# A change to a kernel

A Trainium2 kernel in raw Bass. Each change is traced through the code before it is run; then its result is given, and at the end why.

## The inputs

From the reference program:

~~~python
kernel_name = 'mk_adj_preln_d2_adj_r2_49934f'
_drawn_inputs = setup_inputs
def setup_inputs(seed: int=0):
    np.random.seed(seed)
    _w = jnp.asarray
    def _rec_inputs():
        import jax
        import jax.numpy as jnp
        _gk = jax.random.key(seed)
        x = -0.0006008 + 1.001 * jax.random.normal(jax.random.fold_in(_gk, 1), (4096, 128), jnp.float32)
        _a = jax.random.bernoulli(jax.random.fold_in(_gk, 2), 0.000488281, (4096, 4096))
        adj = _a.astype(jnp.int32)
        return (x, adj)
    x, adj = _rec_inputs()
    def _L0_gnn_setup():
        import jax, jax.numpy as jnp
        import numpy as np
        N, D_IN, D_OUT = (5000, 128, 128)
        key = jax.random.key(seed)
        k1, k2, k3, k4 = jax.random.split(key, 4)
        def xavier(k, shape, gain=1.414):
            fan_in, fan_out = (shape[0], shape[1])
            bound = gain * np.sqrt(6.0 / (fan_in + fan_out))
            return jax.random.uniform(k, shape, jnp.float32, -bound, bound)
        return {'input': jax.random.normal(k1, (N, D_IN), jnp.float32), 'adj': jax.random.randint(k2, (N, N), 0, 2, jnp.int32), 'M': N, 'W': xavier(k3, (D_IN, D_OUT)), 'b': jnp.zeros((D_OUT,), jnp.float32), 'a': xavier(k4, (D_OUT, 1))}
    _L0_gnn_all = _L0_gnn_setup()
    _L0_gnn_in = {k: v for k, v in _L0_gnn_all.items() if k in ('W', 'b', 'a')}
    del _L0_gnn_all
    def _L1_gnn_setup():
        import jax, jax.numpy as jnp
        import numpy as np
        KEEP_RATIO = 0.5
        TEMP = 1.0
        NEG_BIG = -9000000000000000.0
        N_NODE = 4096
        FEA_DIM = 128
        HID_DIM = 128
        key = jax.random.key(seed)
        ks = jax.random.split(key, 7)
        features = jax.random.normal(ks[0], (N_NODE, FEA_DIM), dtype=jnp.float32)
        adj = jax.random.randint(ks[1], (N_NODE, N_NODE), 0, 2, dtype=jnp.int32)
        W1 = jax.random.normal(ks[2], (HID_DIM, FEA_DIM), dtype=jnp.float32) * 0.001
        b1 = jax.random.normal(ks[3], (HID_DIM,), dtype=jnp.float32) * 0.001
        W2 = jax.random.normal(ks[4], (HID_DIM, FEA_DIM), dtype=jnp.float32) * 0.001
        Ww = jax.random.normal(ks[5], (1, HID_DIM), dtype=jnp.float32) * 0.001
        bw = jax.random.normal(ks[6], (1,), dtype=jnp.float32) * 0.001
        return {'features': features, 'adj': adj, 'W1': W1, 'b1': b1, 'W2': W2, 'Ww': Ww, 'bw': bw}
    _L1_gnn_all = _L1_gnn_setup()
    _L1_gnn_in = {k: v for k, v in _L1_gnn_all.items() if k in ('W1', 'b1', 'W2', 'Ww', 'bw')}
    del _L1_gnn_all
    return {'x': x, 'adj': adj, 'L0_gnn_W': _L0_gnn_in['W'], 'L0_gnn_b': _L0_gnn_in['b'], 'L0_gnn_a': _L0_gnn_in['a'], 'L1_gnn_W1': _L1_gnn_in['W1'], 'L1_gnn_b1': _L1_gnn_in['b1'], 'L1_gnn_W2': _L1_gnn_in['W2'], 'L1_gnn_Ww': _L1_gnn_in['Ww'], 'L1_gnn_bw': _L1_gnn_in['bw']}
def setup_inputs(seed=0):
    import zlib
    import numpy as np
    out = dict(_drawn_inputs(seed))
    spreads = {'L0_gnn_b': (0.0, 0.651)}
    factors = {'L1_gnn_W2': 175.775, 'L1_gnn_Ww': 182.468, 'L1_gnn_W1': 64.0, 'L1_gnn_b1': 64.0}
    for name, (base, spread) in spreads.items():
        noise = np.random.default_rng([zlib.crc32(name.encode()), seed]).standard_normal(out[name].shape)
        drawn = base * np.exp(spread * noise) if base else spread * noise
        out[name] = jnp.asarray(drawn.astype(out[name].dtype))
    for name, factor in factors.items():
        out[name] = (out[name] * factor).astype(out[name].dtype)
    return out
~~~

## The kernel

This version passes the check below. Lines that stand in the diff are not repeated here, as marked.

~~~python
from contextlib import ExitStack
import concourse.bass as bass
from concourse import mybir
P = 128
N = 4096
D = 128
JB = N // P
GI = 512
GT = GI // P
NG = N // GI
CJ = 4
NCHUNK = NG * JB // CJ
UNITS = JB // CJ
FLIGHT = 16
AHEAD = 2
RING = 8
E1 = D + 1
LN_EPS = 1e-5
NORM_MAX = float(D) ** 0.5
SPAN = 64.0
G_SCALE = (64.0, 1024.0)
TINY = 1e-37
F32 = mybir.dt.float32
F16 = mybir.dt.float16
BF16 = mybir.dt.bfloat16
I32 = mybir.dt.int32
U8 = mybir.dt.uint8
ALU = mybir.AluOpType
ACT = mybir.ActivationFunctionType
AX_X = mybir.AxisListType.X
RMAX = bass.bass_isa.ReduceOp.max
RADD = bass.bass_isa.ReduceOp.add
EXP_BITS = 0x7F800000
MANT_BITS = 0x007FFFFF
ONE_BITS = 0x3F800000
DVE_SLOTS = ((0, 3, 6), (0, 1, 3, 4, 6))
DVE_PER_GROUP = tuple(len(s) * JB // RING for s in DVE_SLOTS)
ACT_PER_GROUP = tuple(JB - n for n in DVE_PER_GROUP)
def scaled_count(layer, jb, of_dve):
    return sum(1 for j in range(jb + 1) if (j % RING in DVE_SLOTS[layer]) == of_dve)
def gat2_kernel(nc, x, adj_chunks, w0, b0, a0, w1, b1, w2, ww, bw, out):
    x_tiles = x.rearrange("(t p) d -> p t d", p=P)
    out_tiles = out.rearrange("(t p) d -> p t d", p=P)
    with ExitStack() as ctx:
        def sb(name, shape, dt):
            return ctx.enter_context(nc.sbuf_tensor(name, shape, dt))
        def sem(name):
            return ctx.enter_context(nc.semaphore(name))
        mask = sb("mask", [P, NG, JB * GI], U8)
        rows = sb("rows", [P, JB, D], F32)
        gmat = [sb(f"gmat{n}", [P, JB, 2 * E1], F16) for n in range(2)]
        ring = sb("ring", [P, RING, GI], BF16)
        h_sb = sb("h_sb", [P, 2, GT, D], F32)
        hT_sb = sb("hT_sb", [P, GI], F32)
        thT_sb = sb("thT_sb", [P, GI], F32)
# ... lines 56 to 61 stand in the diff
        a1 = sb("a1", [P, 2], F32)
        b0col = sb("b0col", [P, 1], F32)
        wwcol = sb("wwcol", [P, 1], F32)
        bwcol = sb("bwcol", [P, 1], F32)
        uv = sb("uv", [P, 2 * D + 1], F32)
        absw = sb("absw", [P, 2], F32)
        allw = sb("allw", [P, 2], F32)
        wexp = sb("wexp", [P, 2], F32)
        nrm = sb("nrm", [P, 4], F32)
        negc = sb("negc", [P, 1], F32)
        stats = sb("stats", [P, JB, 6], F32)
# ... lines 73 to 78 stand in the diff
        pow2 = [sb(f"pow2{n}", [P, JB], F32) for n in range(2)]
        frac = sb("frac", [P, JB], F32)
        gfrac = sb("gfrac", [P, JB], F32)
        rden = sb("rden", [P, 2, GT], F32)
        vdot = sb("vdot", [P, JB], F32)
        udot = sb("udot", [P, 4, JB], F32)
# ... lines 85 to 92 stand in the diff
        scaled_act = sem("scaled_act")
        blocks_done = sem("blocks_done")
        acc_free = sem("acc_free")
        consts_ready = sem("consts_ready")
        absw_ready = sem("absw_ready")
        allw_ready = sem("allw_ready")
        wwb_ready = sem("wwb_ready")
        uv_summed = sem("uv_summed")
        uv_ready = sem("uv_ready")
        nrm_ready = sem("nrm_ready")
        nrm_root = sem("nrm_root")
        negc_ready = sem("negc_ready")
        w0n_ready = sem("w0n_ready")
        var_ready = sem("var_ready")
        rstd_ready = sem("rstd_ready")
        nbias_ready = sem("nbias_ready")
# ... lines 109 to 115 stand in the diff
        pow2_ready = sem("pow2_ready")
        fg_ready = sem("fg_ready")
        hi_ready = sem("hi_ready")
        lo_ready = sem("lo_ready")
        h2_ready = sem("h2_ready")
        vdot_ready = sem("vdot_ready")
        u_ready = sem("u_ready")
        rho_ready = sem("rho_ready")
        out_ready = sem("out_ready")
        out_landed = [sem(f"out_landed{n}") for n in range(2)]
        dve_step = sem("dve_step")
        pool_step = sem("pool_step")
        block = ctx.enter_context(nc.Block())
        @block.sync
        def _(sp):
            for q in range(4):
                sp.dma_start(rows[:, 8 * q:8 * q + 8, :], x_tiles[:, 8 * q:8 * q + 8, :]).then_inc(x_landed[q], 16)
            for g in range(NG):
                sp.wait_ge(out_ready, GT * (g + 1))
                sp.dma_start(out_tiles[:, GT * g:GT * g + GT, :], sums[:, g % 2, :, 0:D]).then_inc(out_landed[g % 2], 16)
            for n in range(2):
                sp.wait_ge(out_landed[n], 16 * NG // 2)
        @block.gpsimd
        def _(pool):
            step = [0]
            def link(ins):
                step[0] += 1
# ... lines 143 to 170 stand in the diff
                cols = slice(GT * g, GT * g + GT)
                pool.wait_ge(var_ready, 5 + g)
                pool.tensor_tensor(rstd[:, cols], veps[:, cols], minus_half[:, cols], ALU.pow).then_inc(rstd_ready, 1)
            def row_shift(g):
                cols = slice(GT * g, GT * g + GT)
                pool.wait_ge(uv_ready, 1)
                pool.wait_ge(h2_ready, GT * (g + 1))
                link(pool.tensor_tensor(uprod[:], h_sb[:, g % 2, :, :],
                                        uv[:, D:2 * D].rearrange("p (o d) -> p o d", o=1).to_broadcast([P, GT, D]),
                                        ALU.mult))
                w = D // 2
                while w > 1:
                    link(pool.tensor_tensor(uprod[:, :, 0:w], uprod[:, :, 0:w], uprod[:, :, w:2 * w], ALU.add))
                    w //= 2
                link(pool.tensor_tensor(udot[:, 0, cols], uprod[:, :, 0], uprod[:, :, 1], ALU.add))
                link(pool.tensor_scalar(udot[:, 1, cols], udot[:, 0, cols], uv[:, 2 * D:2 * D + 1], bwcol[:, 0:1],
                                        ALU.add, ALU.add))
                pool.wait_ge(negc_ready, 1)
                link(pool.tensor_scalar(udot[:, 2, cols], udot[:, 1, cols], negc[:, 0:1], None, ALU.subtract))
                link(pool.tensor_tensor(udot[:, 3, cols], udot[:, 1, cols], udot[:, 2, cols], ALU.subtract))
                pool.tensor_scalar(udot[:, 3, cols], udot[:, 3, cols], negc[:, 0:1], None,
                                   ALU.subtract).then_inc(u_ready, 1)
            for g in range(NG):
                norm_rows(g)
                if g + 1 + AHEAD < NG:
                    load_adjacency(g + 1 + AHEAD)
                row_shift(g)
        def scaled_waits(eng, layer, g, jb):
            n = (layer * NG + g) * JB + jb
            if layer == 0:
                c = g * UNITS + jb // CJ
                eng.wait_ge(adj_landed[c % FLIGHT], 16 * (c // FLIGHT + 1))
            eng.wait_ge(blocks_done, n + 1)
        @block.scalar
# ... lines 205 to 216 stand in the diff
                act.wait_ge(nbias_ready, b // 2 + 1)
                for t in range(GT):
                    r = GT * b + t
# ... lines 220 to 229 stand in the diff
                act.activation(gmat[layer][:, GT * b:GT * b + GT, 0:E1], fg[:], ACT.Copy).then_inc(hi_ready, 1)
            def scale(layer, g, jbs):
                for jb in jbs:
                    if jb % RING in DVE_SLOTS[layer]:
                        continue
                    act.wait_ge(pow2_ready, layer * NG + jb // GT + 1)
                    scaled_waits(act, layer, g, jb)
                    act.activation(ring[:, jb % RING, :], mask[:, g, jb * GI:(jb + 1) * GI], ACT.Copy,
                                   scale=pow2[layer][:, jb:jb + 1]).then_inc(scaled_act, 1)
            def make_h2(g, n):
                act.wait_ge(nbias_ready, 5 + g)
                for t in range(GT):
                    r = GT * g + t
                    act.activation(h_sb[:, g % 2, t, :], rows[:, r, :], ACT.Relu, bias=nbias[:, r:r + 1],
                                   scale=rstd[:, r:r + 1]).then_inc(h2_ready, 1)
            make_h(0)
# ... lines 246 to 265 stand in the diff
                    act.wait_ge(turned, UNITS)
                    make_h2(g, g)
                if s == 5:
                    act.wait_ge(negc_ready, 1)
                    act.wait_ge(vdot_ready, GT * (g + 1))
                    act.activation(wgt[1][:, GT * g:GT * g + GT], vdot[:, GT * g:GT * g + GT], ACT.Exp,
                                   bias=negc[:, 0:1]).then_inc(wgt_ready, 1)
                if s == 6:
                    make_hi(UNITS + g)
                if s == 7 and g >= 1:
                    make_rho(g - 1)
            def make_rho(g):
                act.wait_ge(u_ready, g + 1)
                act.activation(rho[:, GT * g:GT * g + GT], udot[:, 3, GT * g:GT * g + GT],
                               ACT.Exp).then_inc(rho_ready, 1)
            def layer1_rows(g, s):
                if s == 1:
                    if g >= 2:
                        act.wait_ge(out_ready, GT * (g - 1))
                    else:
# ... lines 286 to 297 stand in the diff
                    make_rho(NG - 1)
            layer1_rows(NG - 1, 1)
        @block.vector
        def _(dve):
            step = [0]
            def mark(ins):
                step[0] += 1
                ins.then_inc(dve_step, 1)
            def settle():
                dve.wait_ge(dve_step, step[0])
            def link(ins):
                mark(ins)
                settle()
            dve.memset(nrm[:], 0.0).then_inc(acc_free, 2)
            def x_stats(q):
                dve.wait_ge(x_landed[q], 16)
                for r in range(8 * q, 8 * q + 8):
                    mark(dve.bn_stats(stats[:, r, :], rows[:, r, :]))
                settle()
                for r in range(8 * q, 8 * q + 8):
                    mark(dve.bn_aggr(meanvar[:, r, :], stats[:, r, :]))
                settle()
                cols = slice(8 * q, 8 * q + 8)
                dve.tensor_scalar(veps[:, cols], meanvar[:, cols, 1], LN_EPS, None, ALU.add).then_inc(var_ready, 1)
            def x_bias(q):
                cols = slice(8 * q, 8 * q + 8)
# ... lines 324 to 358 stand in the diff
                link(dve.tensor_scalar(frac[:, cols].bitcast(I32), w[:, cols].bitcast(I32), MANT_BITS, ONE_BITS,
                                       ALU.bitwise_and, ALU.bitwise_or))
                link(dve.tensor_scalar(gfrac[:, cols], frac[:, cols], G_SCALE[layer], None, ALU.mult))
                if n >= 1:
                    dve.wait_ge(hi_ready, n)
                    dve.wait_ge(lo_ready, n)
# ... lines 365 to 372 stand in the diff
                dve.tensor_tensor(fg[:, :, 0:D], g, f.to_broadcast([P, GT, D]), ALU.mult).then_inc(fg_ready, 1)
            def make_lo(n):
                layer, b = n // NG, n % NG
                dve.wait_ge(hi_ready, n + 1)
                tiles = gmat[layer][:, GT * b:GT * b + GT, :]
                dve.tensor_tensor(tiles[:, :, E1:2 * E1], fg[:], tiles[:, :, 0:E1], ALU.subtract).then_inc(lo_ready, 1)
            def scale(layer, g, jbs):
                for jb in jbs:
                    if jb % RING not in DVE_SLOTS[layer]:
                        continue
                    dve.wait_ge(pow2_ready, layer * NG + jb // GT + 1)
                    scaled_waits(dve, layer, g, jb)
                    dve.tensor_scalar(ring[:, jb % RING, :], mask[:, g, jb * GI:(jb + 1) * GI],
                                      pow2[layer][:, jb:jb + 1], None, ALU.mult).then_inc(scaled_dve, 1)
            def centre():
                dve.wait_ge(nrm_root, 1)
                link(dve.tensor_tensor(nrm[:, 0:1], nrm[:, 3:4], nrm[:, 2:3], ALU.subtract))
                dve.tensor_scalar(negc[:], nrm[:, 0:1], 0.5 * NORM_MAX, None, ALU.mult).then_inc(negc_ready, 1)
            def collect(n):
                dve.wait_ge(blocks_done, RING + JB * (n + 1))
                if n >= NG + 2:
                    dve.wait_ge(out_landed[n % 2], 16 * ((n - NG) // 2))
                b = 4 * (n % 2)
                dve.tensor_reduce(sums[:, n % 2, :, :],
                                  acc[:, b:b + GT, 0:2 * E1].rearrange("p t (h e) -> p t e h", h=2), AX_X,
                                  ALU.add).then_inc(acc_free, 1)
                dve.wait_ge(acc_free, 2 + n + 1)
# ... lines 400 to 415 stand in the diff
                    settle()
                    for r in range(GT * g, GT * g + GT):
# ... lines 418 to 424 stand in the diff
                if s == 4:
                    dve.wait_ge(h2_ready, GT * (g + 1))
                    for t in range(GT):
                        r = GT * g + t
# ... lines 429 to 437 stand in the diff
                rd = rden[:, g % 2, :]
                if s == 1:
                    cols = slice(GT * g, GT * g + GT)
                    collect(n)
                    den = sums[:, n % 2, :, D]
                    link(dve.tensor_scalar(hcoef[:], den, 0.0, -0.5, ALU.is_gt, ALU.mult))
                    link(dve.tensor_scalar(hcoef[:], hcoef[:], 1.0, None, ALU.add))
                    dve.wait_ge(rho_ready, g + 1)
                    link(dve.tensor_tensor(rd, den, rho[:, cols], ALU.mult))
                    link(dve.tensor_scalar(rd, rd, TINY, None, ALU.max))
# ... lines 448 to 491 stand in the diff
            def products(layer, g, jbs, half):
                for jb in jbs:
                    of_dve = jb % RING in DVE_SLOTS[layer]
                    per = (DVE_PER_GROUP if of_dve else ACT_PER_GROUP)
                    base = 0 if layer == 0 else NG * per[0]
                    pe.wait_ge(scaled_dve if of_dve else scaled_act,
                               g * per[layer] + (base + scaled_count(layer, jb, of_dve)))
                    for t in range(GT):
                        mm = pe.matmul(acc[:, bass.ds(half + t, 1), 0:2 * E1].rearrange("p o e -> p (o e)"),
                                       ring[:, jb % RING, t * P:(t + 1) * P], gmat[layer][:, jb, :],
                                       start=(jb == 0), stop=(jb == JB - 1))
                    mm.then_inc(blocks_done, 1)
# ... lines 504 to 549 stand in the diff
            for jb in range(JB):
                if jb % GT == 0:
                    parts_ready(UNITS + jb // GT)
                products(1, 0, [jb], 0)
            with pe.Fori(1, NG) as g:
                pe.wait_ge(acc_free, g + (NG + 1))
                products(1, g, range(JB), pe.snap((g % 2) * GT))
def kernel(x, adj, L0_gnn_W, L0_gnn_b, L0_gnn_a, L1_gnn_W1, L1_gnn_b1, L1_gnn_W2, L1_gnn_Ww, L1_gnn_bw):
    import numpy as np
    import concourse.bacc as bacc
    from concourse.bass_utils import run_bass_kernel_spmd
    a = np.asarray(adj).reshape(NG, GI, JB // CJ, CJ, P).transpose(0, 2, 4, 3, 1)
    arrays = {
        "x": np.asarray(x),
        "adj_chunks": np.ascontiguousarray(a).reshape(NCHUNK, P, CJ * GI),
        "w0": np.asarray(L0_gnn_W),
        "b0": np.asarray(L0_gnn_b).reshape(D, 1),
        "a0": np.asarray(L0_gnn_a),
        "w1": np.asarray(L1_gnn_W1),
        "b1": np.asarray(L1_gnn_b1).reshape(D, 1),
        "w2": np.asarray(L1_gnn_W2),
        "ww": np.asarray(L1_gnn_Ww).reshape(D, 1),
        "bw": np.asarray(L1_gnn_bw).reshape(1, 1),
    }
    nc = bacc.Bacc("TRN2", target_bir_lowering=False, num_devices=1)
    args = [nc.dram_tensor(f"in_{k}", v.shape, mybir.dt.from_np(v.dtype), kind="ExternalInput").ap()
            for k, v in arrays.items()]
    out = nc.dram_tensor("out", (N, D), F32, kind="ExternalOutput").ap()
    gat2_kernel(nc, *args, out)
    r = run_bass_kernel_spmd(nc, [{f"in_{k}": v for k, v in arrays.items()}], core_ids=[0])
    return r.results[0]["out"]
~~~

## The check

Each version is built for the chip and then run in the instruction-level simulator with its race detector on. The run must end, and the outputs must be finite and agree with the reference within bounds. A version can fail by a data race, a semaphore race, a deadlock, NaN or inf, wrong values, a read of memory that it has not written, or a refusal by the build. The simulator fills memory that was never written with NaN and refuses most reads of bytes that still belong to an earlier tile. The race detector takes semaphore waits and drains, with what follows from them, as order. Queue order serves between TensorE's matmuls and transposes, except in the row-tile case below; on another engine it does not order a compute instruction's write after an earlier compute instruction's read, whatever the distance. It also counts as data races, when nothing orders them, two engines on one PSUM bank and 32-partition quadrant, reads included; two matmuls from different row tiles of one tiling mode into one bank and quadrant; and two Pool instructions in which different Q7 cores both read or both write the same 16 partitions, the cores being counted from each operand's start partition. A wait on an engine's compute instruction covers its earlier compute instructions. Most reads of SBUF or PSUM bytes last written under another tensor's name are refused, padding included.

## Change 1, to the kernel above

~~~diff
--- before.py
+++ after.py
@@ -56,6 +56,7 @@
         fg = sb("fg", [P, GT, E1], F32)
         sums = sb("sums", [P, 2, GT, E1], F32)
         uprod = sb("uprod", [P, GT, D], F32)
+        hT = [hT_sb[:], uprod[:].rearrange("p t d -> p (t d)")]
         early = gmat[1][:].rearrange("p j e -> p (j e)").bitcast(F32)
         ident, w0_sb, w0n, ones, wwb = (early[:, n * P:(n + 1) * P] for n in range(5))
         w2w1b1 = early[:, 5 * P:5 * P + 2 * D + 1]
@@ -73,6 +74,7 @@
         meanvar = sb("meanvar", [P, JB, 2], F32)
         veps = sb("veps", [P, JB], F32)
         minus_half = sb("minus_half", [P, JB], F32)
+        half = sb("half", [P, 2], F32)
         rstd = sb("rstd", [P, JB], F32)
         nbias = sb("nbias", [P, JB], F32)
         wgt = [sb(f"wgt{n}", [P, JB], F32) for n in range(2)]
@@ -85,8 +87,11 @@
         rho = sb("rho", [P, JB], F32)
         hcoef = sb("hcoef", [P, GT], F32)
         acc = ctx.enter_context(nc.psum_tensor("acc", [P, 8, GI], F32))
-        pT, pZ, pI, pE = (acc[:, 4 + n, :] for n in range(4))
+        pT, pZ, pI = (acc[:, n:n + 2, :] for n in (0, 2, 4))
+        pE = acc[:, 6, 0:4 * GT].rearrange("p (b t k) -> p b t k", b=2, k=2)
+        pUV = acc[:, 7, 0:2 * D + 1]
         w_landed = sem("w_landed")
+        w1_landed = sem("w1_landed")
         x_landed = [sem(f"x_landed{n}") for n in range(4)]
         adj_landed = [sem(f"adj_landed{n}") for n in range(FLIGHT)]
         scaled_dve = sem("scaled_dve")
@@ -109,7 +114,8 @@
         h_ready = sem("h_ready")
         turned = sem("turned")
         hT_ready = sem("hT_ready")
-        zi_done = sem("zi_done")
+        z_done = sem("z_done")
+        i_done = sem("i_done")
         th_ready = sem("th_ready")
         e_done = sem("e_done")
         wgt_ready = sem("wgt_ready")
@@ -143,28 +149,35 @@
                 ins.then_inc(pool_step, 1)
                 pool.wait_ge(pool_step, step[0])
             def load_adjacency(g):
-                for c in range(UNITS * g, UNITS * (g + 1)):
+                load_chunks(range(UNITS * g, UNITS * (g + 1)))
+            def load_chunks(chunks):
+                for c in chunks:
                     if c >= FLIGHT:
                         pool.wait_ge(adj_landed[c % FLIGHT], 16 * (c // FLIGHT))
-                    u = c % UNITS
+                    g, u = c // UNITS, c % UNITS
                     pool.dma_start(mask[:, g, u * CJ * GI:(u + 1) * CJ * GI],
                                    adj_chunks[c]).then_inc(adj_landed[c % FLIGHT], 16)
+            def norm_x(q):
+                cols = slice(8 * q, 8 * q + 8)
+                pool.wait_ge(var_ready, q + 1)
+                pool.tensor_tensor(rstd[:, cols], veps[:, cols], minus_half[:, cols], ALU.pow).then_inc(rstd_ready, 1)
+            pool.memset(half[:], 0.5)
             pool.memset(minus_half[:], -0.5)
             pool.memset(ones, 1.0)
             link(pool.memset(ident, 0.0))
             link(pool.affine_select(out=ident, in_=ident, compare_op=ALU.not_equal, fill=1.0, base=0,
                                     pattern=[[-1, P]], channel_multiplier=1))
             pool.memset(a1[:, 1:2], 1.0).then_inc(consts_ready, 1)
+            norm_x(0)
             pool.wait_ge(absw_ready, 2)
             pool.partition_all_reduce(allw[:, 0:1], absw[:, 0:1], P, RMAX).then_inc(allw_ready, 1)
             pool.partition_all_reduce(allw[:, 1:2], absw[:, 1:2], P, RADD).then_inc(allw_ready, 1)
-            load_adjacency(0)
-            def norm_x(q):
-                cols = slice(8 * q, 8 * q + 8)
-                pool.wait_ge(var_ready, q + 1)
-                pool.tensor_tensor(rstd[:, cols], veps[:, cols], minus_half[:, cols], ALU.pow).then_inc(rstd_ready, 1)
-            for q in range(4):
+            for q in range(1, 4):
+                load_chunks(range(2 * q - 2, 2 * q))
                 norm_x(q)
+            load_chunks(range(6, UNITS))
+            pool.wait_ge(nrm_ready, 2)
+            pool.tensor_tensor(nrm[:, 2:4], nrm[:, 0:2], half[:], ALU.pow).then_inc(nrm_root, 1)
             for g in range(1, 1 + AHEAD):
                 load_adjacency(g)
             def norm_rows(g):
@@ -205,12 +218,12 @@
         def _(act):
             act.dma_start(w0_sb, w0).then_inc(w_landed, 16)
             act.dma_start(a1[:, 0:1], a0).then_inc(w_landed, 16)
-            act.dma_start(b0col[:], b0).then_inc(w_landed, 16)
-            act.dma_start(w2w1b1[:, 0:D], w2).then_inc(w_landed, 16)
-            act.dma_start(w2w1b1[:, D:2 * D], w1).then_inc(w_landed, 16)
-            act.dma_start(w2w1b1[:, 2 * D:2 * D + 1], b1).then_inc(w_landed, 16)
-            act.dma_start(wwcol[:], ww).then_inc(w_landed, 16)
-            act.dma_start(bwcol[:], bw.to_broadcast([P, 1])).then_inc(w_landed, 16)
+            act.dma_start(b0col[:], b0).then_inc(w1_landed, 16)
+            act.dma_start(w2w1b1[:, 0:D], w2).then_inc(w1_landed, 16)
+            act.dma_start(w2w1b1[:, D:2 * D], w1).then_inc(w1_landed, 16)
+            act.dma_start(w2w1b1[:, 2 * D:2 * D + 1], b1).then_inc(w1_landed, 16)
+            act.dma_start(wwcol[:], ww).then_inc(w1_landed, 16)
+            act.dma_start(bwcol[:], bw.to_broadcast([P, 1])).then_inc(w1_landed, 16)
             def make_h(b):
                 if b >= 2:
                     act.wait_ge(turned, b - 1)
@@ -220,10 +233,10 @@
                     act.activation(h_sb[:, b % 2, t, :], rows[:, r, :], ACT.Relu, bias=nbias[:, r:r + 1],
                                    scale=rstd[:, r:r + 1]).then_inc(h_ready, 1)
             def make_tanh(b):
-                act.wait_ge(zi_done, b + 1)
+                act.wait_ge(z_done, b + 1)
                 if b >= 1:
                     act.wait_ge(e_done, b)
-                act.activation(thT_sb[:], pZ, ACT.Tanh, bias=b0col[:, 0:1], scale=wexp[:, 0:1]).then_inc(th_ready, 1)
+                act.activation(thT_sb[:], pZ[:, b % 2, :], ACT.Tanh, bias=b0col[:, 0:1], scale=wexp[:, 0:1]).then_inc(th_ready, 1)
             def make_hi(n):
                 layer, b = n // NG, n % NG
                 act.wait_ge(fg_ready, n + 1)
@@ -246,20 +259,16 @@
             for it in range(UNITS + 2):
                 if it + 1 < UNITS:
                     make_h(it + 1)
-                if 1 <= it <= UNITS:
-                    make_hi(it - 1)
-                if it >= 2:
-                    scale(0, 0, range(GT * (it - 2), GT * (it - 1)))
                 if it < UNITS:
                     make_tanh(it)
-                if it < UNITS:
-                    act.wait_ge(e_done, it + 1)
-                    act.activation(wgt[0][:, GT * it:GT * it + GT],
-                                   pE.rearrange("p (c k) -> p c k", k=2)[:, 0:GT, 0], ACT.Exp).then_inc(wgt_ready, 1)
-            act.wait_ge(nrm_ready, 2)
-            act.activation(nrm[:, 2:4], nrm[:, 0:2], ACT.Sqrt).then_inc(nrm_root, 1)
+                if 1 <= it <= UNITS:
+                    b = it - 1
+                    act.wait_ge(e_done, b + 1)
+                    act.activation(wgt[0][:, GT * b:GT * b + GT], pE[:, b % 2, :, 0], ACT.Exp).then_inc(wgt_ready, 1)
+                if it >= 2:
+                    make_hi(it - 2)
             def layer0_rows(g, s):
-                if s == 3:
+                if s == 4:
                     if g >= 2:
                         act.wait_ge(u_ready, g - 1)
                         act.wait_ge(fg_ready, UNITS + g - 1)
@@ -286,12 +295,12 @@
                         act.wait_ge(u_ready, NG)
                         act.wait_ge(fg_ready, 2 * UNITS)
                     make_h2(g, NG + g)
-            for n in range(1, 2 * NG):
+            for n in range(2 * NG):
                 layer, g = n // NG, n % NG
                 for s in range(UNITS):
-                    if n <= NG:
+                    if 1 <= n <= NG:
                         layer0_rows(n - 1, s)
-                    else:
+                    elif n > NG:
                         layer1_rows(n - 1 - NG, s)
                     scale(layer, g, range(GT * s, GT * s + GT))
                 if n == NG:
@@ -324,35 +333,24 @@
                 dve.wait_ge(rstd_ready, q + 1)
                 dve.scalar_tensor_tensor(out=nbias[:, cols], in0=meanvar[:, cols, 0], scalar=-1.0, in1=rstd[:, cols],
                                          op0=ALU.mult, op1=ALU.mult).then_inc(nbias_ready, 1)
-            dve.wait_ge(w_landed, 16 * 8)
+            x_stats(0)
+            dve.wait_ge(w_landed, 16 * 2)
             dve.tensor_reduce(absw[:, 0:1], w0_sb, AX_X, ALU.max, apply_absolute_value=True).then_inc(absw_ready, 1)
             dve.tensor_reduce(absw[:, 1:2], a1[:, 0:1], AX_X, ALU.max, apply_absolute_value=True).then_inc(absw_ready, 1)
-            dve.wait_ge(consts_ready, 1)
-            dve.tensor_scalar(wwb, ones, wwcol[:, 0:1], None, ALU.mult).then_inc(wwb_ready, 1)
-            x_stats(0)
+            x_bias(0)
             dve.wait_ge(allw_ready, 2)
             link(dve.tensor_scalar(wexp[:, 0:1].bitcast(I32), allw[:, 0:1].bitcast(I32), EXP_BITS, None,
                                    ALU.bitwise_and))
             link(dve.tensor_scalar(wexp[:, 1:2].bitcast(I32), wexp[:, 0:1].bitcast(I32), -1.0, float(254 << 23),
                                    ALU.mult, ALU.add))
             dve.tensor_scalar(w0n, w0_sb, wexp[:, 1:2], None, ALU.mult).then_inc(w0n_ready, 1)
-            x_bias(0)
-            dve.wait_ge(uv_summed, 1)
-            dve.tensor_copy(uv[:], acc[:, 0, 0:2 * D + 1]).then_inc(uv_ready, 1)
-            dve.wait_ge(uv_ready, 1)
-            link(dve.tensor_scalar(uprod[:, 0, :], uv[:, 0:D], 0.0, None, ALU.max))
-            link(dve.tensor_scalar(uprod[:, 1, :], uv[:, 0:D], 0.0, None, ALU.min))
-            dve.tensor_tensor_reduce(uprod[:, 2, :], uprod[:, 0, :], uprod[:, 0, :], 1.0, 0.0, ALU.mult, ALU.add,
-                                     nrm[:, 0:1]).then_inc(nrm_ready, 1)
-            dve.tensor_tensor_reduce(uprod[:, 3, :], uprod[:, 1, :], uprod[:, 1, :], 1.0, 0.0, ALU.mult, ALU.add,
-                                     nrm[:, 1:2]).then_inc(nrm_ready, 1)
             def weigh(n):
                 layer, b = n // NG, n % NG
                 cols = slice(GT * b, GT * b + GT)
                 w = wgt[layer]
                 dve.wait_ge(wgt_ready, n + 1)
                 if layer == 0:
-                    link(dve.scalar_tensor_tensor(out=w[:, cols], in0=pE.rearrange("p (c k) -> p c k", k=2)[:, 0:GT, 1],
+                    link(dve.scalar_tensor_tensor(out=w[:, cols], in0=pE[:, b % 2, :, 1],
                                                   scalar=0.0, in1=w[:, cols], op0=ALU.not_equal, op1=ALU.mult))
                 dve.tensor_scalar(pow2[layer][:, cols].bitcast(I32), w[:, cols].bitcast(I32), EXP_BITS, None,
                                   ALU.bitwise_and).then_inc(pow2_ready, 1)
@@ -365,8 +363,8 @@
                 f = gfrac[:, cols].rearrange("p (t o) -> p t o", o=1)
                 mark(dve.tensor_copy(fg[:, :, D:E1], f))
                 if layer == 0:
-                    dve.wait_ge(zi_done, b + 1)
-                    g = pI.rearrange("p (t d) -> p t d", t=GT)
+                    dve.wait_ge(i_done, b + 1)
+                    g = pI[:, b % 2, :].rearrange("p (t d) -> p t d", t=GT)
                 else:
                     g = h_sb[:, b % 2, :, :]
                 settle()
@@ -400,16 +398,16 @@
             def layer0_rows(g, s):
                 cols = slice(GT * g, GT * g + GT)
                 rd = rden[:, g % 2, :]
-                if s == 0:
+                if s == 1:
                     collect(g)
                     link(dve.tensor_scalar(rd, sums[:, g % 2, :, D], TINY, None, ALU.max))
                     link(dve.reciprocal(rd, rd))
                     link(dve.tensor_scalar(rd, rd, wexp[:, 0:1], None, ALU.mult))
+                if s == 2:
                     for t in range(GT):
                         mark(dve.scalar_tensor_tensor(out=rows[:, GT * g + t, :], in0=sums[:, g % 2, t, 0:D],
                                                       scalar=rden[:, g % 2, t:t + 1], in1=rows[:, GT * g + t, :],
                                                       op0=ALU.mult, op1=ALU.add))
-                if s == 1:
                     settle()
                     for r in range(GT * g, GT * g + GT):
                         mark(dve.bn_stats(stats[:, r, :], rows[:, r, :]))
@@ -418,7 +416,7 @@
                         mark(dve.bn_aggr(meanvar[:, r, :], stats[:, r, :]))
                     settle()
                     dve.tensor_scalar(veps[:, cols], meanvar[:, cols, 1], LN_EPS, None, ALU.add).then_inc(var_ready, 1)
-                if s == 2:
+                if s == 3:
                     dve.wait_ge(rstd_ready, 5 + g)
                     dve.scalar_tensor_tensor(out=nbias[:, cols], in0=meanvar[:, cols, 0], scalar=-1.0,
                                              in1=rstd[:, cols], op0=ALU.mult, op1=ALU.mult).then_inc(nbias_ready, 1)
@@ -429,9 +427,9 @@
                         dve.tensor_tensor_reduce(hT_sb[:, t * D:(t + 1) * D], h_sb[:, g % 2, t, :], uv[:, 0:D], 1.0, 0.0, ALU.mult,
                                                  ALU.add, vdot[:, r:r + 1]).then_inc(vdot_ready, 1)
                     dve.wait_ge(vdot_ready, GT * (g + 1))
+                if s == 5:
+                    weigh(UNITS + g)
                 if s == 6:
-                    weigh(UNITS + g)
-                if s == 7:
                     make_lo(UNITS + g)
             def layer1_rows(g, s):
                 n = NG + g
@@ -448,44 +446,61 @@
                     link(dve.reciprocal(rd, rd))
                     link(dve.scalar_tensor_tensor(out=rd, in0=rd, scalar=0.5, in1=rho[:, cols], op0=ALU.mult,
                                                   op1=ALU.mult))
+                if s == 2:
                     for t in range(GT):
                         mark(dve.scalar_tensor_tensor(out=sums[:, n % 2, t, 0:D], in0=sums[:, n % 2, t, 0:D],
                                                       scalar=rden[:, g % 2, t:t + 1], in1=rows[:, GT * g + t, :],
                                                       op0=ALU.mult, op1=ALU.add))
-                if s == 2:
                     settle()
+                if s == 3:
                     dve.wait_ge(h2_ready, GT * (NG + g + 1))
                     for t in range(GT):
                         dve.scalar_tensor_tensor(out=sums[:, n % 2, t, 0:D], in0=h_sb[:, g % 2, t, :],
                                                  scalar=hcoef[:, t:t + 1], in1=sums[:, n % 2, t, 0:D],
                                                  op0=ALU.mult, op1=ALU.add).then_inc(out_ready, 1)
+            def spread_ww():
+                dve.wait_ge(consts_ready, 1)
+                dve.wait_ge(w1_landed, 16 * 6)
+                dve.tensor_scalar(wwb, ones, wwcol[:, 0:1], None, ALU.mult).then_inc(wwb_ready, 1)
+            def weight_norms():
+                dve.wait_ge(uv_summed, 1)
+                dve.tensor_copy(uv[:], pUV).then_inc(uv_ready, 1)
+                dve.wait_ge(uv_ready, 1)
+                link(dve.tensor_scalar(uprod[:, 0, :], uv[:, 0:D], 0.0, None, ALU.max))
+                link(dve.tensor_scalar(uprod[:, 1, :], uv[:, 0:D], 0.0, None, ALU.min))
+                dve.tensor_tensor_reduce(uprod[:, 2, :], uprod[:, 0, :], uprod[:, 0, :], 1.0, 0.0, ALU.mult, ALU.add,
+                                         nrm[:, 0:1]).then_inc(nrm_ready, 1)
+                dve.tensor_tensor_reduce(uprod[:, 3, :], uprod[:, 1, :], uprod[:, 1, :], 1.0, 0.0, ALU.mult, ALU.add,
+                                         nrm[:, 1:2]).then_inc(nrm_ready, 1)
             for it in range(UNITS + 2):
-                if 1 <= it <= UNITS:
-                    weigh(it - 1)
                 if it < UNITS:
                     dve.wait_ge(turned, it + 1)
-                    if it >= 1:
-                        dve.wait_ge(zi_done, it)
-                    dve.tensor_copy(hT_sb[:], pT).then_inc(hT_ready, 1)
-                if it in (0, 2, 4):
-                    x_stats(it // 2 + 1)
-                if 1 <= it <= UNITS:
-                    make_lo(it - 1)
-                if it in (0, 2, 4):
-                    x_bias(it // 2 + 1)
+                    if it >= 2:
+                        dve.wait_ge(i_done, it - 1)
+                    dve.tensor_copy(hT[it % 2], pT[:, it % 2, :]).then_inc(hT_ready, 1)
+                if it in (0, 1, 3):
+                    x_stats((it + 3) // 2)
                 if it >= 2:
-                    scale(0, 0, range(GT * (it - 2), GT * (it - 1)))
-            centre()
-            for n in range(1, 2 * NG):
+                    weigh(it - 2)
+                if it in (0, 1, 3):
+                    x_bias((it + 3) // 2)
+                if it >= 2:
+                    make_lo(it - 2)
+                if it == 2:
+                    spread_ww()
+            weight_norms()
+            for n in range(2 * NG):
                 layer, g = n // NG, n % NG
                 for s in range(UNITS):
-                    if n <= NG:
+                    scale(layer, g, range(GT * s, GT * s + GT))
+                    if 1 <= n <= NG:
                         layer0_rows(n - 1, s)
-                    else:
+                    elif n > NG:
                         layer1_rows(n - 1 - NG, s)
-                    scale(layer, g, range(GT * s, GT * s + GT))
-            layer1_rows(NG - 1, 1)
-            layer1_rows(NG - 1, 2)
+                    if n == 0 and s == 4:
+                        centre()
+            for s in range(UNITS):
+                layer1_rows(NG - 1, s)
         @block.tensor
         def _(pe):
             pe.nop().then_inc(blocks_done, RING)
@@ -504,46 +519,44 @@
             def parts_ready(n):
                 pe.wait_ge(hi_ready, n + 1)
                 pe.wait_ge(lo_ready, n + 1)
-            pe.wait_ge(wwb_ready, 1)
-            pe.matmul(acc[:, 0, 0:2 * D + 1], wwb, w2w1b1, start=True, stop=True).then_inc(uv_summed, 1)
+            def transposes(b):
+                pe.wait_ge(h_ready, GT * (b + 1))
+                if b >= 2:
+                    pe.wait_ge(hT_ready, b - 1)
+                for t in range(GT):
+                    mm = pe.transpose(pT[:, b % 2, t * P:(t + 1) * P], h_sb[:, b % 2, t, :], ident)
+                mm.then_inc(turned, 1)
+            pe.wait_ge(consts_ready, 1)
+            transposes(0)
             pe.wait_ge(w0n_ready, 1)
-            pe.wait_ge(consts_ready, 1)
-            for it in range(UNITS + 2):
-                b = it - 2
-                if it < UNITS:
-                    pe.wait_ge(h_ready, GT * (it + 1))
-                    if it >= 1:
-                        pe.wait_ge(hT_ready, it)
-                    for t in range(GT):
-                        mm = pe.transpose(pT[:, t * P:(t + 1) * P], h_sb[:, it % 2, t, :], ident)
-                    mm.then_inc(turned, 1)
-                if it >= 2:
-                    if b == 0:
-                        pe.wait_ge(uv_ready, 1)
-                        pe.wait_ge(acc_free, 1)
-                    parts_ready(b)
-                    products(0, 0, range(GT * b, GT * b + 2), 0)
+            for it in range(UNITS + 1):
+                if it + 1 < UNITS:
+                    transposes(it + 1)
                 if it < UNITS:
                     pe.wait_ge(hT_ready, it + 1)
-                    if it >= 1:
-                        pe.wait_ge(th_ready, it)
-                        pe.wait_ge(fg_ready, it)
-                    pe.matmul(pZ, w0n, hT_sb[:], start=True, stop=True)
-                    for t in range(GT):
-                        mm = pe.matmul(pI[:, t * P:(t + 1) * P], hT_sb[:, t * P:(t + 1) * P], w0n, start=True,
-                                       stop=True)
-                    mm.then_inc(zi_done, 1)
-                if it >= 2:
-                    products(0, 0, range(GT * b + 2, GT * b + 4), 0)
-                if it < UNITS:
-                    pe.wait_ge(th_ready, it + 1)
-                    if it >= 1:
-                        pe.wait_ge(pow2_ready, it)
-                    for t in range(GT):
-                        mm = pe.matmul(pE[:, 2 * t:2 * t + 2], thT_sb[:, t * P:(t + 1) * P], a1[:], start=True,
-                                       stop=True)
+                    if it >= 2:
+                        pe.wait_ge(th_ready, it - 1)
+                    pe.matmul(pZ[:, it % 2, :], w0n, hT[it % 2], start=True, stop=True).then_inc(z_done, 1)
+                    if it >= 2:
+                        pe.wait_ge(fg_ready, it - 1)
+                    for t in range(GT):
+                        mm = pe.matmul(pI[:, it % 2, t * P:(t + 1) * P], hT[it % 2][:, t * P:(t + 1) * P], w0n,
+                                       start=True, stop=True)
+                    mm.then_inc(i_done, 1)
+                if it >= 1:
+                    b = it - 1
+                    pe.wait_ge(th_ready, b + 1)
+                    if b >= 2:
+                        pe.wait_ge(pow2_ready, b - 1)
+                    for t in range(GT):
+                        mm = pe.matmul(pE[:, b % 2, t, :], thT_sb[:, t * P:(t + 1) * P], a1[:], start=True, stop=True)
                     mm.then_inc(e_done, 1)
-            with pe.Fori(1, NG) as g:
+                if it == 4:
+                    pe.wait_ge(wwb_ready, 1)
+                    pe.matmul(pUV, wwb, w2w1b1, start=True, stop=True).then_inc(uv_summed, 1)
+            pe.wait_ge(uv_ready, 1)
+            parts_ready(UNITS - 1)
+            with pe.Fori(0, NG) as g:
                 pe.wait_ge(acc_free, g + 1)
                 products(0, g, range(JB), pe.snap((g % 2) * GT))
             pe.wait_ge(acc_free, NG + 1)
~~~

### Trace

1. Inventory, in diff order.
 - `hT` pairs `hT_sb` with a flat view of `uprod` ([P,512] F32 each). New SBUF tensor `half`, [P,2] F32.
 - PSUM map: `pT` banks 0-1, `pZ` 2-3, `pI` 4-5, `pE` bank 6 (two 8-column halves), `pUV` bank 7.
 - New semaphores: `w1_landed`, `z_done`, `i_done` (replacing `zi_done`).
 - Pool: `load_chunks`, earlier `norm_x(0)`, root of `nrm` by `pow`.
 - ACT: `b0col`, `w2w1b1`, `wwcol`, `bwcol` move to `w1_landed`; tanh reads `pZ[:, b % 2]`; exp and hi lag; layer-0 scaling leaves the prologue; layer0 stage 3 becomes 4.
 - DVE: `x_stats(0)` first; `w_landed` wait falls from 128 to 32; stages shift by one; `spread_ww`, `weight_norms` and `centre` move.
 - PE: prologue pipelined over `it` 0..8, UV matmul at `it == 4`, products for g=0 join the Fori.

2. `hT` reuse. DVE at it=2 overwrites `hT[0]` after `i_done` 1. PE issues Z(0) and I(0) before that increment, and the Trainium skill's TensorE page has matmuls complete in program order, so both reads are over. At it=7 `hT[1]` needs `i_done` 6, which is I(5), its previous user. `weight_norms` writes `uprod` after `make_lo(7)`, hence after `hi_ready` 8, ACT's `e_done` 8 and I(7). Closed. The name is `uprod` for writer and readers alike.

3. Can the prologue deadlock? ACT `make_h(2)` at it=1 needs `nbias_ready` 2, from DVE it=0. `make_h(4)` at it=3 needs 3, from DVE it=1; `make_h(6)` at it=5 needs 4, from DVE it=3. DVE it=2 `weigh(0)` needs `wgt_ready` 1, from ACT it=1 after `e_done` 1, from PE it=1. PE it=2 needs `fg_ready` 1, from that `weigh(0)`, which needs only `i_done` 1. PE it=4 needs `wwb_ready` 1, from DVE it=2. Every wait looks back to work that can proceed. Pool's `nrm_ready` 2 needs chunks from nobody. Closed.

4. `half`: written by Pool memset before `link(pool.memset(ident, 0.0))`, whose `pool_step` wait covers earlier Pool instructions. It is SBUF F32, and so is `nrm`. DVE's initial memset of `nrm` precedes `nrm_ready`. Closed by those waits.

5. Handover of banks to products. Before the Fori PE has `uv_ready` 1, `hi_ready` 8 and `lo_ready` 8, with `hT_ready` 8 and `th_ready` 8 already waited on. Those cover reads of banks 0-5, of `pE` by exp(7) (earlier than `make_hi(7)` on ACT) and by `weigh(7)`, and of bank 7. `acc_free` starts at 2, so g=0 and g=1 pass at 1 and 2. Blocks: `blocks_done` starts at 8, and block n waits for n+1, so slot reuse follows block n-8. Closed.

6. Who orders the moved `b0col`? The writer is now `act.dma_start(b0col[:], b0).then_inc(w1_landed, 16)`. The first reader is `act.activation(thT_sb[:], pZ[:, b % 2, :], ACT.Tanh, bias=b0col[:, 0:1], ...)` with b=0. Waits before it: `z_done` 1, plus `make_h(0)` and `make_h(1)`'s `nbias_ready` 1. Behind `z_done` 1 stand PE's `consts_ready` 1, `h_ready`, `w0n_ready` 1 and `hT_ready` 1. Behind `w0n_ready` stands DVE's `dve.wait_ge(w_landed, 16 * 2)`, which covers only `w0_sb` and `a1[:, 0:1]`. The only printed `w1_landed` wait is in `spread_ww`, at DVE it=2, while `hT_ready` 1 is DVE it=0. ACT's own lines from its first DMA to `make_tanh(0)` hold no such wait. Previously `16 * 8` reached this tanh through `w0n_ready`. The Trainium skill's DMA page gives the completion semaphore as the order an author has, and issuing on the same queue is no substitute. So the DMA write of `b0col` and the tanh read are unordered: a data race on every schedule, even where the bytes have long since landed.

7. The other operands of that group: `wwcol` and `w2w1b1` are read after `w1_landed` 96 (DVE directly, PE through `wwb_ready`), six DMAs at 16 each. `bwcol` is read by Pool in `row_shift` after `uv_ready`, which follows the same wait. Those close.

8. `pT`, `pZ` and `pI` halves sit in separate banks; do `pE` halves? `pE = acc[:, 6, 0:4 * GT]` puts both in bank 6. PE at it=2 runs E(1): `pe.wait_ge(th_ready, 2)`, and for b=1 no `pow2_ready` wait. ACT at it=1 issues tanh(1), giving `th_ready` 2, and only then exp(0), which reads `pE[:, 0, :, 0]`. So `th_ready` 2 does not include exp(0). PE's other it=2 waits include `fg_ready` 1: `weigh(0)` waits for `wgt_ready` 1, and exp(0) increments that. Thus exp(0) and DVE's `pE` read in `weigh(0)` are before `fg_ready` 1, and PE waits on it before I(2), ahead of E(1). This first trip is closed.

9. Trip E(2), at it=3: `fg_ready` 2 is waited on before I(3), covering exp(1) and `weigh(1)`. In general E(b) at it=b+1 follows `fg_ready` b, up to b=6. For b=7, at it=8, the `it < UNITS` block is skipped. E(7) then has `th_ready` 8 and `pow2_ready` 6 only. ACT at it=7 does tanh(7), then exp(6), then `make_hi(5)`. So exp(6) reads bank 6 half 0 after the increment that releases E(7), which writes bank 6 half 1 on the same quadrants; `pow2_ready` 6 covers only `weigh(5)`. DVE's `weigh(6)` read is unordered too. The Trainium skill's PSUM page has two engines on one bank and quadrant collide even at disjoint columns. A second race, of the same class.

10. Weighing. Deadlock, SBUF reuse and the handover to products close. Two unordered pairs remain, both data races: `b0col` DMA against tanh(0), met first, and E(7) against exp(6) and `weigh(6)` in bank 6. Stale or unwritten `b0col` would need a very slow DMA, since layer-norm work comes first. The forecast is a race report.

Verdict before the run: it fails with a data race (chance of passing: 3 in 100).

### Result

The version failed with a data race.

~~~text
RaceCondition: Single-core race (core 0)
READ(b0col) without proper synchronization with prior op WRITE(b0col) that updates w1_landed to 16, but this READ only waited on w1_landed >= 0. The prior op is SDMA packets on HWDGE queue of Activation (qActDynamicHW) engines 0,1,2,3,4,5,6,7,8,9,10,11,12,13,14,15 (#2 on engine 0).
Prior Instruction I-439 : ACT DMACopy out=[dt.float32@b0col_set:[[1, 128], [1, 1]]] in=[dt.float32@in_b0_set:[[1, 128], [1, 1]]] queue=qActDynamicHW mode=Copy oob_is_err=True cce_op=AluOpType.bypass single_packet=False ant_dge_precooked=True  update:S[w1_landed]+=16
Current Instruction I-456 : ACT Activation wait:S[z_done]>=1 out=[dt.float32@thT_sb_set:[[512, 128], [1, 512]]] in=[dt.float32@acc_set+1024:[[4096, 128], [1, 512]], dt.float32@b0col_set:[[1, 128], [1, 1]], dt.float32@wexp_set:[[2, 128], [1, 1]], 0] func=ActivationFunctionType.Tanh  update:S[th_ready]++1
~~~

## Trying a fix

Step 6 found this: I-439 is the `b0col` DMA behind `w1_landed` 16, I-456 the tanh that waits only on `z_done` 1. Step 9's bank 6 race, E(7) against exp(6) and `weigh(6)`, needs a wait too.

~~~diff
--- before.py
+++ after.py
@@ -219,5 +219,5 @@
             act.dma_start(w0_sb, w0).then_inc(w_landed, 16)
             act.dma_start(a1[:, 0:1], a0).then_inc(w_landed, 16)
-            act.dma_start(b0col[:], b0).then_inc(w1_landed, 16)
+            act.dma_start(b0col[:], b0).then_inc(w_landed, 16)
             act.dma_start(w2w1b1[:, 0:D], w2).then_inc(w1_landed, 16)
             act.dma_start(w2w1b1[:, D:2 * D], w1).then_inc(w1_landed, 16)
@@ -335,5 +335,5 @@
                                          op0=ALU.mult, op1=ALU.mult).then_inc(nbias_ready, 1)
             x_stats(0)
-            dve.wait_ge(w_landed, 16 * 2)
+            dve.wait_ge(w_landed, 16 * 3)
             dve.tensor_reduce(absw[:, 0:1], w0_sb, AX_X, ALU.max, apply_absolute_value=True).then_inc(absw_ready, 1)
             dve.tensor_reduce(absw[:, 1:2], a1[:, 0:1], AX_X, ALU.max, apply_absolute_value=True).then_inc(absw_ready, 1)
@@ -461,5 +461,5 @@
             def spread_ww():
                 dve.wait_ge(consts_ready, 1)
-                dve.wait_ge(w1_landed, 16 * 6)
+                dve.wait_ge(w1_landed, 16 * 5)
                 dve.tensor_scalar(wwb, ones, wwcol[:, 0:1], None, ALU.mult).then_inc(wwb_ready, 1)
             def weight_norms():
@@ -547,6 +547,6 @@
                     b = it - 1
                     pe.wait_ge(th_ready, b + 1)
-                    if b >= 2:
-                        pe.wait_ge(pow2_ready, b - 1)
+                    if b >= 1:
+                        pe.wait_ge(pow2_ready, b)
                     for t in range(GT):
                         mm = pe.matmul(pE[:, b % 2, t, :], thT_sb[:, t * P:(t + 1) * P], a1[:], start=True, stop=True)
~~~

Three DMAs now make `w_landed` 48 and five make `w1_landed` 80, both full totals; 48 reaches tanh(0) through `w0n_ready` and `z_done`. `pow2_ready` 7 follows `weigh(6)`, hence `wgt_ready` 7 and exp(6), before E(7). For b up to 6 the larger count already follows from `fg_ready`; `weigh(6)` needs nothing of E(7), so no cycle arises. The remaining risk is a fault later in the moved stages that the first report hid. Chance of passing: 85 in 100.

The patched version passed the check.

The pass confirms both waits together; neither was tested alone, and the patched version was not run on a chip. It cures the fault. The early DVE wait now includes a third DMA, and E(7) must now follow the `pE` read and the `pow2_ready` increment of `weigh(6)`, though not the rest of it; `fg_ready` 7 before E(7) would also serve, though later.

## Why change 1 failed

Before the change `16 * 8` on `w_landed`, ahead of `w0n`, protected the read of `b0col`. The Trainium skill's DMA page decides the case: only the full completion count shows that the data has landed, and a dependent access must wait for it. A chip has the same hazard, since a late DMA would give tanh a stale bias. How often that would happen is not run.

The trace in hindsight. The forecast was right, and step 6 decided it. Two steps need mending. Step 3 says `weigh(0)` "needs only `i_done` 1", but it also begins with `dve.wait_ge(wgt_ready, n + 1)`, here 1, as the same step had said; the conclusion of no deadlock stands. The second race of steps 9 and 10 holds on recount. Step 10's count of two unordered pairs is short: bank 6 alone has E(7) against exp(6), E(7) against `weigh(6)`, and a pair the trace missed, ACT's exp(7) read against DVE's `weigh(6)` read. Exp(7) waits for `e_done` 8, and in the failing version E(7) behind it does not wait for `weigh(6)`; reads by two engines count too. In the patched version E(7) waits for `pow2_ready` 7, which follows the `pE` read of `weigh(6)`, so all three pairs are ordered. No run reported the bank 6 races. Step 10's "very slow DMA" is a guess about timing.

To carry over. When DMAs are split over a second semaphore so that an early wait can be shortened, list every operand of each early instruction, a bias column included, and trace each one that a DMA writes to a wait for the full count on the semaphore its DMA now increments.
